# A change to a kernel

A Trainium2 kernel in Tile. Each change is traced through the code before it is run; then its result is given, and at the end why.

## The inputs

From the reference program:

~~~python
kernel_name = 'mk_gnn_resnorm_d2_gnn_r8_10e588'
~~~

The reference program's inputs, by name, type and shape:

~~~text
x: float32 [2500, 256]
src: int32 [82500]
dst: int32 [82500]
edge_type_8: int32 [82500]
edge_weight1: float32 [82500, 1]
L0_gnn_basis: float32 [2, 8, 256, 256]
L0_gnn_coeff: float32 [2, 8, 8]
L0_gnn_bias: float32 [2, 256]
L1_gnn_W_in: float32 [256, 256]
L1_gnn_b_in: float32 [256]
L1_gnn_W_agg: float32 [3, 256, 256]
L1_gnn_W_self: float32 [3, 256, 256]
L1_gnn_b_hid: float32 [3, 256]
L1_gnn_W_out: float32 [256, 256]
L1_gnn_b_out: float32 [256]
~~~

## The kernel

This version passes the check below.

~~~python
import math
from contextlib import ExitStack
import numpy as np
import concourse.bass as bass
import concourse.tile as tile
from concourse import mybir
from concourse._compat import with_exitstack
F32 = mybir.dt.float32
F16 = mybir.dt.float16
I32 = mybir.dt.int32
AF = mybir.ActivationFunctionType
OP = mybir.AluOpType
AX = mybir.AxisListType
PSUM = bass.MemoryType.PSUM
DRAM = bass.MemoryType.DRAM
P = 128
N = 2500
E = 82500
D = 256
R = 8
B = 8
EPS = 1e-5
NCH = -(-E // P)
LAST = E - (NCH - 1) * P
NT = -(-N // P)
TRI = [(0, 7), (2, 12), (5, 16)]
QUI = [(0, 7), (2, 12), (5, 16), (9, 20), (12, 25)]
TW, QW = 16, 25
NTRI, NQUI = NCH // 3, NCH // 5
assert NTRI * 3 == NCH and NQUI * 5 == NCH
GT = 8
NG = -(-NTRI // GT)
NPAD = N + 28
DB = 512
NDB = -(-N // DB)
SC = 32.0
SW = 256.0
MARGIN = 4.8
GA = 15
SA = 8
GAP = 24
LAGA = 26
PARTS = [(0, 6), (6, 12), (12, 16)]
BATCH = [(264, 17), (456, 13), (592, 5)]
def rows_of(t):
    return min(P, N - t * P)
def group_tiles():
    mean = E / N
    def dev(e):
        t = e / E
        return MARGIN * math.sqrt((E - N) * t * (1 - t)) + 40
    lo, hi = [], []
    for g in range(NG):
        e0, e1 = g * GT * 3 * P, min((g + 1) * GT * 3 * P, E) - 1
        lo.append(max(0, math.floor((e0 - dev(e0)) / mean) - 1) // P)
        hi.append((min(N, math.ceil((e1 + dev(e1)) / mean) + 2) - 1) // P)
    return lo, hi
TLO, THI = group_tiles()
NB = len(TRI) + len(QUI) + 1
def shape_constants():
    g = np.arange(NCH) // (GT * 3)
    crow = np.stack([np.array(TLO)[g] * P, np.array(THI)[g] * P])
    p = np.arange(P)
    ccol = np.concatenate([(p % TW)[:, None], (p[:, None] % 16 == np.arange(16)[None, :])], 1)
    cmax = np.array([b for _, b in TRI] + [b for _, b in QUI] + [P])
    cmin = np.array([a for a, _ in TRI] + [a for a, _ in QUI] + [0])
    return crow.astype(np.float32), ccol.astype(np.float32), np.concatenate([cmin, cmax]).astype(np.float32)
def bcast_rows(ap, n):
    return bass.AP(tensor=ap.tensor, offset=ap.offset, ap=[[0, P], [1, n]])
class Steps:
    def __init__(self):
        self.work = {}
        self.now = -1
    def at(self, step, fn, *args):
        assert step > self.now
        self.work.setdefault(step, []).append((fn, args))
    def run_until(self, step):
        while self.now < step:
            self.now += 1
            for fn, args in self.work.pop(self.now, ()):
                fn(*args)
def layernorm(nc, pool, y, n, eps):
    st = pool.tile([P, nc.vector.BN_STATS_DIM], F32, name="st")
    nc.vector.bn_stats(st[:n], y[:n])
    mv = pool.tile([P, nc.vector.BN_AGGR_DIM], F32, name="mv")
    nc.vector.bn_aggr(mv[:n], st[:n])
    sd = pool.tile([P, 1], F32, name="sd")
    nc.scalar.activation(sd[:n], mv[:n, 1:2], AF.Sqrt, bias=eps[:n])
    nc.vector.reciprocal(sd[:n], sd[:n])
    nc.vector.tensor_scalar(y[:n], y[:n], mv[:n, 0:1], sd[:n], op0=OP.subtract, op1=OP.mult)
def general(ctx, tc, x, srcT, dstT, etT, nrmT, basis, coeff, bias, w_in, b_in, w_agg, w_self, b_hid,
            w_out, b_out, out, x_d, h_d, x1_d):
    nc = tc.nc
    one = ctx.enter_context(tc.tile_pool(name="g_one", bufs=1))
    two = ctx.enter_context(tc.tile_pool(name="g_two", bufs=2))
    ps_s = ctx.enter_context(tc.tile_pool(name="g_ps_s", bufs=1, space=PSUM))
    ps_o = ctx.enter_context(tc.tile_pool(name="g_ps_o", bufs=1, space=PSUM))
    H = NT // 2
    iota = one.tile([P, H * P], F32, name="g_iota")
    nc.gpsimd.iota(iota, pattern=[[1, H * P]], base=0, channel_multiplier=0,
                   allow_small_or_imprecise_dtypes=True)
    iop = one.tile([P, 1], F32, name="g_iop")
    nc.gpsimd.iota(iop, pattern=[[0, 1]], base=0, channel_multiplier=1,
                   allow_small_or_imprecise_dtypes=True)
    ident = one.tile([P, P], F32, name="g_ident")
    nc.vector.tensor_scalar(ident, iota[:, :P], iop, None, op0=OP.is_equal)
    eps = one.tile([P, 1], F32, name="g_eps")
    nc.vector.memset(eps, EPS)
    zero = one.tile([P, 2 * D], F32, name="g_zero")
    nc.vector.memset(zero, 0.0)
    ones = one.tile([P, D], F32, name="g_ones")
    nc.vector.memset(ones, 1.0)
    src = one.tile([P, NCH], I32, name="g_src")
    nc.sync.dma_start(src, srcT)
    rel = one.tile([P, NCH], I32, name="g_rel")
    nc.sync.dma_start(rel, etT)
    dst_i = one.tile([P, NCH], I32, name="g_dsti")
    nc.sync.dma_start(dst_i, dstT)
    nrm = one.tile([P, NCH], F32, name="g_nrm")
    nc.sync.dma_start(nrm, nrmT)
    dst = one.tile([P, NCH], F32, name="g_dst")
    nc.vector.tensor_copy(dst, dst_i)
    srcf = one.tile([P, NCH], F32, name="g_srcf")
    nc.vector.tensor_copy(srcf, src)
    srcr = one.tile([P, NCH], I32, name="g_srcr")
    nc.vector.tensor_scalar(srcr, src, float(R), None, op0=OP.mult)
    nc.vector.tensor_add(rel, srcr, rel)
    W0 = one.tile([P, 2, 2, R, D], F32, name="g_W0")
    cb = one.tile([P, B, 2, R], F32, name="g_cb")
    for b in range(B):
        nc.sync.dma_start(cb[:, b], bcast_rows(coeff[16 * b], 2 * R).rearrange("p (l r) -> p l r", l=2))
    for l in range(2):
        for h in range(2):
            for b in range(B):
                bs = two.tile([P, D], F32, name="g_bs")
                nc.sync.dma_start(bs, basis[l, b, h * P:(h + 1) * P])
                for r in range(R):
                    if b == 0:
                        nc.vector.tensor_scalar(W0[:, l, h, r], bs, cb[:, b, l, r:r + 1], None, op0=OP.mult)
                    else:
                        nc.vector.scalar_tensor_tensor(W0[:, l, h, r], bs, cb[:, b, l, r:r + 1], W0[:, l, h, r],
                                                       op0=OP.mult, op1=OP.add)
    mats = [w_in] + [w[l] for l in range(3) for w in (w_agg, w_self)] + [w_out]
    W1 = one.tile([P, len(mats), 2, D], F32, name="g_W1")
    for k, m in enumerate(mats):
        nc.sync.dma_start(W1[:, k], m.rearrange("(h p) o -> p h o", p=P))
    rows = [bias[0], bias[1], b_in, b_hid[0], b_hid[1], b_hid[2], b_out]
    bb = one.tile([P, len(rows), D], F32, name="g_bb")
    for k, m in enumerate(rows):
        nc.sync.dma_start(bb[:, k], bcast_rows(m, D))
    deg = one.tile([P, NT], F32, name="g_deg")
    def transposed(y, n):
        pt = ps_o.tile([P, 2, P], F32, name="g_pt")
        for f in range(2):
            nc.tensor.transpose(pt[:, f, :n], y[:n, f * P:(f + 1) * P], ident[:n, :n])
        yT = two.tile([P, 2, P], F32, name="g_yT")
        nc.vector.tensor_copy(yT[:, :, :n], pt[:, :, :n])
        return yT
    def segment_sum(table, ix, seg, weights, finish):
        for half in range(2):
            acc = ps_s.tile([P, H // 2, 2 * D], F32, name="g_acc")
            for k in range(H // 2):
                nc.tensor.matmul(acc[:, k], zero[:, :P], zero, start=True, stop=False, skip_group_check=True)
            def chunk(c, n):
                m = two.tile([P, 3], F32, name="g_m")
                nc.vector.tensor_scalar(m[:n, 0:1], seg[:n, c], -float(half * H * P), None, op0=OP.add)
                if weights:
                    nc.vector.tensor_copy(m[:n, 1:2], nrm[:n, c])
                else:
                    nc.vector.memset(m[:n, 1:2], 1.0)
                v = ones
                if table is not None:
                    o = two.tile([P, 1], I32, name="g_o")
                    nc.vector.tensor_copy(o[:n], ix[:n, c])
                    v = two.tile([P, D], F32, name="g_v")
                    nc.gpsimd.indirect_dma_start(
                        out=v[:n], out_offset=None, in_=table,
                        in_offset=bass.IndirectOffsetOnAxis(ap=o[:n, 0:1], axis=0))
                S = two.tile([P, H, P], F32, name="g_S")
                nc.vector.tensor_scalar(S[:n].rearrange("p a b -> p (a b)"), iota[:n], m[:n, 0:1], m[:n, 1:2],
                                        op0=OP.is_equal, op1=OP.mult)
                for k in range(H):
                    nc.tensor.matmul(acc[:, k // 2, (k % 2) * D:(k % 2 + 1) * D], S[:n, k], v[:n],
                                     start=False, stop=False, skip_group_check=True)
            with tc.For_i(0, NCH - 1, 1) as i:
                chunk(bass.ds(i, 1), P)
            chunk(slice(NCH - 1, NCH), LAST)
            for k in range(H):
                finish(half * H + k, acc[:, k // 2, (k % 2) * D:(k % 2 + 1) * D])
    def project(h):
        for t in range(NT):
            n = rows_of(t)
            y = two.tile([P, D], F32, name="g_y")
            nc.sync.dma_start(y[:n], h[t * P:t * P + n])
            yT = transposed(y, n)
            xr = two.tile([P, R, D], F32, name="g_xr")
            for r in range(0, R, 2):
                po = ps_o.tile([P, 2, D], F32, name="g_po")
                for q in range(2):
                    for f in range(2):
                        nc.tensor.matmul(po[:n, q], yT[:, f, :n], W0[:, layer, f, r + q], start=(f == 0), stop=(f == 1))
                nc.scalar.copy(xr[:n, r:r + 2], po[:n])
            nc.sync.dma_start(x_d[t * P:t * P + n], xr[:n])
    def product(ins, n, b):
        po = ps_o.tile([P, D], F32, name="g_pm")
        for k, (yT, m) in enumerate(ins):
            for f in range(2):
                nc.tensor.matmul(po[:n], yT[:, f, :n], W1[:, m, f], start=(k + f == 0),
                                 stop=(k == len(ins) - 1 and f == 1))
        z = two.tile([P, D], F32, name="g_z")
        nc.vector.tensor_add(z[:n], po[:n], bb[:n, b])
        return z
    def end_rel(t, acc):
        n = rows_of(t)
        y = two.tile([P, D], F32, name="g_y")
        nc.vector.tensor_add(y[:n], acc[:n], bb[:n, layer])
        if layer == 0:
            nc.scalar.activation(y[:n], y[:n], AF.Relu)
            nc.sync.dma_start(h_d[0][t * P:t * P + n], y[:n])
            return
        xt = two.tile([P, D], F32, name="g_xt")
        nc.sync.dma_start(xt[:n], x[t * P:t * P + n])
        nc.vector.tensor_add(y[:n], y[:n], xt[:n])
        layernorm(nc, two, y, n, eps)
        nc.sync.dma_start(x1_d[t * P:t * P + n], y[:n])
        z = product([(transposed(y, n), 0)], n, 2)
        nc.sync.dma_start(h_d[1][t * P:t * P + n], z[:n])
    for layer in range(2):
        project(h_d[0] if layer else x)
        segment_sum(x_d.rearrange("n r o -> (n r) o"), rel, dst, True, end_rel)
    def end_degree(t, acc):
        nc.vector.tensor_scalar(deg[:, t:t + 1], acc[:, 0:1], 1.0, None, op0=OP.max)
    segment_sum(None, None, srcf, False, end_degree)
    nc.vector.reciprocal(deg, deg)
    def end_mean(t, acc):
        n = rows_of(t)
        y = two.tile([P, D], F32, name="g_y")
        nc.vector.tensor_scalar(y[:n], acc[:n], deg[:n, t:t + 1], None, op0=OP.mult)
        aT = transposed(y, n)
        xt = two.tile([P, D], F32, name="g_xt")
        nc.sync.dma_start(xt[:n], h_d[(layer + 1) % 2][t * P:t * P + n])
        hT = transposed(xt, n)
        z = product([(aT, 1 + 2 * layer), (hT, 2 + 2 * layer)], n, 3 + layer)
        nc.scalar.activation(z[:n], z[:n], AF.Relu)
        if layer < 2:
            nc.sync.dma_start(h_d[layer % 2][t * P:t * P + n], z[:n])
            return
        q = product([(transposed(z, n), 7)], n, 6)
        xt = two.tile([P, D], F32, name="g_xt")
        nc.sync.dma_start(xt[:n], x1_d[t * P:t * P + n])
        nc.vector.tensor_add(q[:n], q[:n], xt[:n])
        layernorm(nc, two, q, n, eps)
        nc.sync.dma_start(out[t * P:t * P + n], q[:n])
    for layer in range(3):
        segment_sum(h_d[(layer + 1) % 2], dst_i, srcf, False, end_mean)
@with_exitstack
def gnn_kernel(ctx, tc, x, srcT, dstT, etT, nrmT, dst3, dst5, dst5q, dstk, crow, ccol, cbnd,
               basis, coeff, bias, w_in, b_in, w_agg, w_self, b_hid, w_out, b_out, out):
    nc = tc.nc
    ctx.enter_context(tc.manual_schedule())
    dram = ctx.enter_context(tc.tile_pool(name="dram", bufs=1, space=DRAM))
    wr_d = dram.tile([2, 2, R, D, D], F16, name="wr_d")
    h1_d = dram.tile([N, D], F32, name="h1_d")
    x1_d = dram.tile([N, D], F32, name="x1_d")
    h2_d = dram.tile([N, D], F32, name="h2_d")
    xr_d = dram.tile([N, R, D], F32, name="xr_d")
    part_d = dram.tile([NDB, 2, P, DB], F32, name="part_d")
    ideg_d = dram.tile([1, N], F32, name="ideg_d")
    fl = ctx.enter_context(tc.tile_pool(name="fl", bufs=1, side="right"))
    NF = 2 * NT + 2 * NB + 1
    ok = fl.tile([P, NF], F32, name="ok")
    bad = fl.tile([P, 1], I32, name="bad")
    with ExitStack() as fast:
        fast_path(fast, tc, x, srcT, dstT, etT, nrmT, dst3, dst5, dst5q, dstk, crow, ccol, cbnd,
                  basis, coeff, bias, w_in, b_in, w_agg, w_self, b_hid, w_out, b_out, out,
                  wr_d, h1_d, x1_d, part_d, ideg_d, ok)
    with tc.tile_pool(name="end", bufs=1) as end, tc.tile_pool(name="ps_end", bufs=1, space=PSUM) as ps_end:
        one = end.tile([P, P], F32, name="one")
        nc.vector.memset(one, 1.0)
        s = end.tile([P, 1], F32, name="s")
        nc.vector.reduce_sum(s, ok, axis=AX.X)
        ps = ps_end.tile([P, 1], F32, name="ps")
        nc.tensor.matmul(ps, one, s, start=True, stop=True)
        nc.vector.tensor_scalar(bad, ps, float(2 * N + P * 2 * NB + NDB), None, op0=OP.not_equal)
    v = nc.values_load(bad[0:1, 0:1], min_val=0, max_val=1)
    with tc.If(v > 0):
        with ExitStack() as gctx:
            general(gctx, tc, x, srcT, dstT, etT, nrmT, basis, coeff, bias, w_in, b_in, w_agg, w_self, b_hid,
                    w_out, b_out, out, xr_d, [h1_d, h2_d], x1_d)
def fast_path(ctx, tc, x, srcT, dstT, etT, nrmT, dst3, dst5, dst5q, dstk, crow, ccol, cbnd,
              basis, coeff, bias, w_in, b_in, w_agg, w_self, b_hid, w_out, b_out, out,
              wr_d, h1_d, x1_d, part_d, ideg_d, ok):
    nc = tc.nc
    keep = ctx.enter_context(tc.tile_pool(name="keep", bufs=1, side="right"))
    AT = keep.tile([P, NT, NPAD], F16, name="AT")
    ATz = AT.rearrange("p a b -> p (a b)").bitcast(F32)
    const = ctx.enter_context(tc.tile_pool(name="const", bufs=1))
    l0 = ctx.enter_context(ExitStack())
    edge = l0.enter_context(tc.tile_pool(name="edge", bufs=1))
    idx = edge.tile([P, NCH], I32, name="idx")
    HEAD = 48
    nc.sync.dma_start(idx[:, :HEAD], srcT[:, :HEAD])
    ident = const.tile([P, P], F32, name="ident")
    iota = const.tile([P, P], F32, name="iota")
    nc.gpsimd.iota(iota, pattern=[[1, P]], base=0, channel_multiplier=0,
                   allow_small_or_imprecise_dtypes=True)
    iop = const.tile([P, 1], F32, name="iop")
    nc.gpsimd.iota(iop, pattern=[[0, 1]], base=0, channel_multiplier=1,
                   allow_small_or_imprecise_dtypes=True)
    ccs = const.tile([P, 17], F32, name="ccs")
    eps = const.tile([P, 1], F32, name="eps")
    ones = const.tile([P, P], F16, name="ones")
    id16 = const.tile([P, P], F16, name="id16")
    one_r = const.tile([1, P], F32, name="one_r")
    gpool = l0.enter_context(tc.tile_pool(name="gpool", bufs=GA + 2))
    spool = l0.enter_context(tc.tile_pool(name="spool", bufs=SA + 4))
    apool = l0.enter_context(tc.tile_pool(name="apool", bufs=2))
    rpool = l0.enter_context(tc.tile_pool(name="rpool", bufs=2))
    ps_a = l0.enter_context(tc.tile_pool(name="ps_a", bufs=2, space=PSUM))
    ps_t = l0.enter_context(tc.tile_pool(name="ps_t", bufs=1, space=PSUM))
    ps_acc = l0.enter_context(tc.tile_pool(name="ps_acc", bufs=3, space=PSUM))
    nrm = edge.tile([P, NCH], F32, name="nrm")
    key = edge.tile([P, NCH], F32, name="key")
    bk = edge.tile([P, NG], F32, name="bk")
    bias_r = edge.tile([1, 2, D], F32, name="bias_r")
    W = edge.tile([P, 2, 2, R, D], F16, name="W")
    l01 = ExitStack()
    build = l01.enter_context(tc.tile_pool(name="build", bufs=1))
    bwork = l01.enter_context(tc.tile_pool(name="bwork", bufs=8))
    ps_b = l01.enter_context(tc.tile_pool(name="ps_b", bufs=2, space=PSUM))
    iota16 = build.tile([P, NT * 13], F16, name="iota16")
    nc.gpsimd.iota(iota16, pattern=[[1, NT * 13]], base=0, channel_multiplier=0,
                   allow_small_or_imprecise_dtypes=True)
    sl = build.tile([P, NCH], F32, name="sl")
    keyA = build.tile([P, NCH], F32, name="keyA")
    bq = build.tile([1, NQUI], I32, name="bq")
    bmx = build.tile([P, NB], F32, name="bmx")
    bmn = build.tile([P, NB], F32, name="bmn")
    gathered = {}
    def gather(layer, c, table):
        n = P if c < NCH - 1 else LAST
        g = gpool.tile([P, D], F32, name="g")
        nc.gpsimd.indirect_dma_start(
            out=g[:n], out_offset=None, in_=table,
            in_offset=bass.IndirectOffsetOnAxis(ap=idx[:n, c:c + 1], axis=0))
        gathered[layer, c] = g
    for c in range(GA):
        gather(0, c, x)
    steps = Steps()
    prep_ctx = ExitStack()
    prep = prep_ctx.enter_context(tc.tile_pool(name="prep", bufs=1))
    ti = prep.tile([P, NCH], I32, name="ti")
    tj = prep.tile([P, NCH], I32, name="tj")
    tb = prep.tile([P, NCH], I32, name="tb")
    rel3 = prep.tile([P, NCH], F32, name="rel3")
    def keys(c0, c1):
        s = slice(c0, c1)
        nc.sync.dma_start(ti[:, s], dstT[:, s])
        nc.sync.dma_start(tb[:, s], bcast_rows(dst3[c0:c1], c1 - c0))
        nc.sync.dma_start(tj[:, s], etT[:, s])
        nc.sync.dma_start(nrm[:, s], nrmT[:, s])
        if c0:
            nc.sync.dma_start(idx[:, s], srcT[:, s])
    def keys_1(c0, c1):
        s = slice(c0, c1)
        nc.vector.tensor_sub(rel3[:, s], ti[:, s], tb[:, s])
        for j, (a, b) in enumerate(TRI):
            s = slice(c0 + j, c1, 3)
            nc.vector.tensor_scalar(key[:, s], tj[:, s], float(b - a), float(a), op0=OP.mult, op1=OP.subtract)
        s = slice(c0, c1)
        nc.vector.tensor_add(key[:, s], key[:, s], rel3[:, s])
    keys(0, HEAD)
    nc.sync.dma_start(ccs, ccol)
    nc.vector.tensor_scalar(ident, iota, iop, None, op0=OP.is_equal)
    nc.vector.tensor_copy(id16, ident)
    keys_1(0, HEAD)
    nc.vector.memset(eps, EPS)
    nc.vector.memset(ones, 1.0)
    nc.vector.memset(one_r, 1.0)
    nc.vector.memset(ok, 0.0)
    cf = prep.tile([P, 2, R], F32, name="cf")
    nc.scalar.dma_start(cf.rearrange("p l r -> p (l r)"), coeff)
    mix = prep.tile([P, 2, R, 16], F32, name="mix")
    nc.vector.tensor_mul(mix, cf[:, :, :, None].to_broadcast([P, 2, R, 16]),
                         ccs[:, None, None, 1:17].to_broadcast([P, 2, R, 16]))
    def w_load(l, q):
        bs = prep.tile([P, 2, D], F32, name="bs", bufs=4)
        nc.sync.dma_start(bs, basis[l].rearrange("b (i k) o -> (b i) k o", k=16)[:, 2 * q:2 * q + 2])
        return bs
    def w_mix(l, q, bs, pool, name):
        wo = prep.tile([P, 2, 2, D], F16, name="wo", bufs=2)
        pw = pool.tile([P, 2, D], F32, name=name)
        nc.tensor.matmul(pw, mix[:, l].rearrange("p r i -> p (r i)"), bs, start=True, stop=True)
        nc.scalar.mul(wo[:, 0], pw, SW)
        nc.vector.scalar_tensor_tensor(wo[:, 1], pw, SW, wo[:, 0], op0=OP.mult, op1=OP.subtract)
        nc.scalar.dma_start(wr_d[l].rearrange("t r (i k) o -> (r i) t k o", k=16)[:, :, 2 * q:2 * q + 2], wo)
    def load_w(l):
        for t in range(2):
            for h in range(2):
                nc.sync.dma_start(W[:, t, h], wr_d[l, t, :, h * P:(h + 1) * P].rearrange("r p o -> p r o"))
    bss = [w_load(0, q) for q in range(4)]
    keys(HEAD, NCH)
    def w_first(q):
        w_mix(0, q, bss[q], ps_b, "pb")
        if q < 4:
            bss.append(w_load(0, q + 4))
        if q == 7:
            load_w(0)
    for q in range(8):
        steps.at(3 + 2 * q, w_first, q)
    tk = prep.tile([P, NG], I32, name="tk")
    def keys_2():
        keys_1(HEAD, NCH)
    def keys_3():
        nc.sync.dma_start(tk, dstk)
        nc.sync.dma_start(tb, bcast_rows(dst5, NCH))
        nc.sync.dma_start(bq, dst5q)
        nc.sync.dma_start(bias_r, bias[None])
    def keys_4():
        nc.vector.tensor_scalar(tj, idx, 127, None, op0=OP.bitwise_and)
        nc.vector.tensor_copy(sl, tj)
        nc.vector.tensor_scalar(tj, idx, 7, None, op0=OP.logical_shift_right)
        nc.vector.tensor_sub(rel3, ti, tb)
        for j, (a, b) in enumerate(QUI):
            s = slice(j, NCH, 5)
            nc.vector.tensor_scalar(keyA[:, s], tj[:, s], float(b - a), float(a), op0=OP.mult, op1=OP.subtract)
        nc.vector.tensor_add(keyA, keyA, rel3)
        nc.vector.tensor_copy(bk, tk)
        nc.vector.tensor_scalar(bk, bk, ccs[:, 0:1], None, op0=OP.add)
    def check_row(row):
        nc.sync.dma_start(tb if row is dst3 else tb.bitcast(F32), bcast_rows(row, NCH))
    def check(k, m, k_max=None, k_min=None):
        for j in range(m):
            v = rel3[:, j:NCH:m]
            if k_max is not False:
                nc.vector.tensor_reduce(bmx[:, k + j:k + j + 1], v, axis=AX.X, op=OP.max)
            if k_min is not False:
                nc.vector.tensor_reduce(bmn[:, k + j:k + j + 1], v, axis=AX.X, op=OP.min)
    def checks(k):
        if k == 0:
            check(3, 5)
            check_row(dst3)
        elif k == 1:
            nc.vector.tensor_sub(rel3, ti, tb)
            check(0, 3)
            check_row(crow[0])
        elif k == 2:
            nc.vector.tensor_sub(rel3, ti, tb.bitcast(F32))
            check(8, 1, k_max=False)
            check_row(crow[1])
        elif k == 3:
            nc.vector.tensor_sub(rel3, ti, tb.bitcast(F32))
            check(8, 1, k_min=False)
            bnd = prep.tile([P, 2 * NB], F32, name="bnd")
            nc.sync.dma_start(bnd, bcast_rows(cbnd, 2 * NB))
            nc.vector.tensor_tensor(ok[:, 2 * NT:2 * NT + NB], bmn, bnd[:, :NB], op=OP.is_ge)
            nc.vector.tensor_tensor(ok[:, 2 * NT + NB:2 * NT + 2 * NB], bmx, bnd[:, NB:], op=OP.is_lt)
    NZ = NT * NPAD // 2
    ZA = 16
    def zero(k):
        n = NZ // ZA
        (nc.vector.memset(ATz[:, k * n:(k + 1) * n], 0.0) if k % 3 == 2 else
         nc.scalar.memzero(ATz[:, k * n:(k + 1) * n]))
    for k in range(ZA):
        steps.at(1 + 2 * k, zero, k)
    steps.at(4, keys_2)
    steps.at(8, keys_3)
    steps.at(20, keys_4)
    w2 = []
    for q in range(8):
        t = 24 * (q + 7) + 13
        steps.at(t - 6, lambda q=q: w2.append(w_load(1, q)))
        steps.at(t, lambda q=q: w_mix(1, q, w2[q], ps_t, "pt"))
    for k in range(4):
        steps.at(400 + 8 * k, checks, k)
    steps.at(430, prep_ctx.close)
    pbs, ohs_, ohd_ = {}, {}, {}
    def count_hot(c):
        n = P if c < NCH - 1 else LAST
        a, b = QUI[c % 5]
        w = b - a
        ohs_[c] = ohs = bwork.tile([P, P], F16, name="ohs")
        nc.vector.tensor_scalar(ohs[:n], iota16[:n, :P], sl[:n, c:c + 1], None, op0=OP.is_equal)
        ohd_[c] = ohd = bwork.tile([P, NT * 13], F16, name="ohd")
        nc.vector.tensor_scalar(ohd[:n, :NT * w], iota16[:n, :NT * w], keyA[:n, c:c + 1], None, op0=OP.is_equal)
    def count_mm(c):
        n = P if c < NCH - 1 else LAST
        q, j = divmod(c, 5)
        a, b = QUI[j]
        if j == 0:
            pbs[q] = ps_b.tile([P, NT, QW], F32, name="pb")
        nc.tensor.matmul(pbs[q][:, :, a:b], ohs_.pop(c)[:n],
                         ohd_.pop(c)[:n, :NT * (b - a)].rearrange("p (s d) -> p s d", s=NT),
                         start=(j == 0), stop=(j == 4), skip_group_check=True)
    def count_add(q):
        v = nc.vector.value_load(bq[0:1, q:q + 1], min_val=0, max_val=N)
        s = AT[:, :, bass.ds(v, QW)]
        nc.vector.tensor_add(s, s, pbs.pop(q))
    for c in range(NCH):
        steps.at(c + LAGA, count_hot, c)
        steps.at(c + LAGA + 3, count_mm, c)
        if c % 5 == 4:
            steps.at(c + LAGA + 5, count_add, c // 5)
    tiles_of, first_group, last_group = [], {}, {}
    for g in range(NG):
        tiles_of.append(range(TLO[g], THI[g] + 1))
        for t in tiles_of[-1]:
            first_group.setdefault(t, g)
            last_group[t] = g
    def l0_layer(layer, s0, table, finalize):
        acc, agg, S_, psA_ = {}, {}, {}, {}
        def hot(c):
            n = P if c < NCH - 1 else LAST
            a, b = TRI[c % 3]
            S_[c] = S = spool.tile([P, R * 11], F32, name="S")
            nc.vector.tensor_scalar(S[:n, :R * (b - a)], iota[:n, :R * (b - a)], key[:n, c:c + 1],
                                    nrm[:n, c:c + 1], op0=OP.is_equal, op1=OP.mult)
        def scatter(c):
            n = P if c < NCH - 1 else LAST
            k, j = divmod(c, 3)
            a, b = TRI[j]
            g, bank, bt = k // GT, k // 2, k % 2
            if k % GT == 0 and j == 0:
                agg[g] = apool.tile([P, 2, 2 * R, P], F16, name="agg")
            if bt == 0 and j == 0:
                psA_[bank] = ps_a.tile([P, 2 * R, 2 * TW], F32, name="psA")
            G, S = gathered.pop((layer, c)), S_.pop(c)
            for h in range(2):
                nc.tensor.matmul(psA_[bank][:, h * R:(h + 1) * R, bt * TW + a:bt * TW + b], G[:n, h * P:(h + 1) * P],
                                 S[:n, :R * (b - a)].rearrange("p (r d) -> p r d", r=R),
                                 start=(bt == 0 and j == 0 and h == 0), stop=(j == 2), skip_group_check=True)
            if j == 2 and (bt == 1 or k == NTRI - 1):
                o = (k % GT - bt) * TW
                hi, lo = [agg[g][:, q, :, o:o + (bt + 1) * TW] for q in range(2)]
                ps = psA_.pop(bank)[:, :, :(bt + 1) * TW]
                nc.scalar.mul(hi, ps, SC)
                nc.vector.scalar_tensor_tensor(lo, ps, SC, hi, op0=OP.mult, op1=OP.subtract)
        def transform(g, part, m, st):
            if part == 0:
                st["pt"] = ps_t.tile([P, D], F32, name="pt")
            for i in range(part * 4, part * 4 + 4):
                for q, t in ((0, 0), (0, 1), (1, 0)):
                    nc.tensor.matmul(st["pt"][:m], agg[g][:, q, i, :m], W[:, t, i // R, i % R],
                                     start=(i == 0 and q == t), stop=(i == 2 * R - 1 and q == 1))
            if part == 3:
                agg.pop(g)
        def select(g, m, st):
            for t in tiles_of[g]:
                st[t] = sel = rpool.tile([P, P], F32, name="sel", bufs=3)
                nc.vector.tensor_scalar(sel[:m], iota[:m], bk[:m, g:g + 1], -float(P * t),
                                        op0=OP.subtract, op1=OP.is_equal)
        def rows(g, m, st):
            st["rows"] = rpool.tile([P, D], F32, name="rows", bufs=3)
            nc.scalar.mul(st["rows"][:m], st["pt"][:m], 1.0 / (SC * SW))
        def spread(g, m, st):
            for t in tiles_of[g]:
                if g == first_group[t]:
                    acc[t] = ps_acc.tile([P, D], F32, name="acc")
                    nc.tensor.matmul(acc[t], one_r, bias_r[:, layer], start=True, stop=False)
                nc.tensor.matmul(acc[t], st[t][:m], st["rows"][:m], start=False, stop=(g == last_group[t]))
        for c in range(NCH):
            s = s0 + c
            if c + GA < NCH:
                steps.at(s, gather, layer, c + GA, table)
            if c + SA < NCH:
                steps.at(s, hot, c + SA)
            steps.at(s, scatter, c)
        end = 0
        for g in range(NG):
            m = min(GT, NTRI - g * GT) * TW
            e = s0 + min((g + 1) * GT * 3, NCH) - 1
            if g == 0 and layer == 0:
                e += 8
            st = {}
            for part in range(4):
                steps.at(e + 5 + part, transform, g, part, m, st)
            steps.at(e + 6, select, g, m, st)
            steps.at(e + 9, rows, g, m, st)
            steps.at(e + 11, spread, g, m, st)
            for t in tiles_of[g]:
                if g == last_group[t]:
                    end = max(end, finalize(e + 12, t, acc))
        return hot, end
    def finish_1(s, t, acc):
        n = rows_of(t)
        def a():
            h = rpool.tile([P, D], F32, name="rows", bufs=3)
            nc.scalar.activation(h[:n], acc.pop(t)[:n], AF.Relu)
            nc.sync.dma_start(h1_d[t * P:t * P + n], h[:n])
        steps.at(s, a)
        return s
    hot, end1 = l0_layer(0, 0, x, finish_1)
    for c in range(SA):
        hot(c)
    S1 = NCH + GAP
    assert end1 < S1 - 2
    steps.run_until(end1)
    hp = ctx.enter_context(tc.tile_pool(name="hp", bufs=1, side="right"))
    hl = [hp.tile([P, NT, 2, D], F16, name="hl0"), None]
    bh = hp.tile([P, 3, 2], F32, name="bh")
    Wm = [hp.tile([P, 2, 2, 2, D], F16, name="Wm0"), None]
    l02 = ExitStack()
    env = {}
    def open_2():
        l01.close()
        env["one"] = l02.enter_context(tc.tile_pool(name="l02a", bufs=1))
        env["work"] = l02.enter_context(tc.tile_pool(name="work", bufs=2))
        env["ps_m"] = l02.enter_context(tc.tile_pool(name="ps_m", bufs=1, space=PSUM))
        env["ps_p"] = l02.enter_context(tc.tile_pool(name="ps_p", bufs=1, space=PSUM))
        env["Win"] = Win = env["one"].tile([P, 2, D], F32, name="Win")
        nc.sync.dma_start(Win, w_in.rearrange("(h p) o -> p h o", p=P))
        env["bin"] = bin_r = env["one"].tile([1, D], F32, name="bin_r")
        nc.sync.dma_start(bin_r, b_in[None])
        env["bo"] = bo_bc = env["one"].tile([P, D], F32, name="bo_bc")
        nc.sync.dma_start(bo_bc, bcast_rows(b_out, D))
    def layernorm(pool, y, n, okc, low):
        st = pool.tile([P, nc.vector.BN_STATS_DIM], F32, name="st")
        nc.vector.bn_stats(st[:n], y[:n])
        mv = pool.tile([P, nc.vector.BN_AGGR_DIM], F32, name="mv")
        nc.vector.bn_aggr(mv[:n], st[:n])
        sd = pool.tile([P, 1], F32, name="sd")
        nc.scalar.activation(sd[:n], mv[:n, 1:2], AF.Sqrt, bias=eps[:n])
        nc.vector.tensor_scalar(ok[:n, okc:okc + 1], mv[:n, 1:2], 2.0 ** -10 if low else 1e30, None,
                                op0=OP.is_gt if low else OP.is_lt)
        def rest():
            nc.vector.reciprocal(sd[:n], sd[:n])
            nc.vector.tensor_scalar(y[:n], y[:n], mv[:n, 0:1], sd[:n], op0=OP.subtract, op1=OP.mult)
        return rest
    def finish_2(s, t, acc):
        n = rows_of(t)
        d0 = t * P
        st = {}
        def fetch():
            st["x"] = xt = env["work"].tile([P, D], F32, name="xt")
            nc.sync.dma_start(xt[:n], x[d0:d0 + n])
        def a():
            work = env["work"]
            st["y"] = y = work.tile([P, D], F32, name="y")
            nc.vector.tensor_add(y[:n], acc.pop(t)[:n], st["x"][:n])
            st["ln"] = layernorm(work, y, n, t, True)
        def b():
            st["ln"]()
        def c():
            st["pT"] = pT = env["ps_m"].tile([P, 2, P], F32, name="pm")
            for f in range(2):
                nc.tensor.transpose(pT[:, f, :n], st["y"][:n, f * P:(f + 1) * P], ident[:n, :n])
        def d():
            st["xT"] = xT = env["work"].tile([P, 2, P], F32, name="xT")
            nc.scalar.copy(xT[:, :, :n], st["pT"][:, :, :n])
        def e():
            st["ph"] = ph = env["ps_m"].tile([P, D], F32, name="pm")
            nc.tensor.matmul(ph[:n], one_r[:, :n], env["bin"], start=True, stop=False)
            for f in range(2):
                nc.tensor.matmul(ph[:n], st["xT"][:, f, :n], env["Win"][:, f], start=False, stop=(f == 1))
        def f():
            nc.scalar.mul(hl[0][:n, t, 0], st["ph"][:n], SC)
        def g():
            nc.vector.scalar_tensor_tensor(hl[0][:n, t, 1], st["ph"][:n], SC, hl[0][:n, t, 0],
                                           op0=OP.mult, op1=OP.subtract)
        def end():
            nc.vector.tensor_add(st["y"][:n], st["y"][:n], env["bo"][:n])
            nc.sync.dma_start(x1_d[d0:d0 + n], st["y"][:n])
        for (t0, t1), (start, _) in zip(PARTS, BATCH):
            assert not t0 <= t < t1 or s + 6 < S1 + start, (t, s + 6 - S1)
        steps.at(s - 3, fetch)
        for k, fn in enumerate((a, b, c, d, e, f, g, end)):
            steps.at(s + k, fn)
        return s + 7
    def flip(i, j0):
        js = range(j0, min(j0 + 4, NT))
        ni, nj = rows_of(i), min(4 * P, N - j0 * P)
        px = env["ps_p"].tile([P, 2, 4, P], F16, name="pp")
        for k, j in enumerate(js):
            n = rows_of(j)
            nc.tensor.transpose(px[:n, 0, k, :ni], AT[:ni, i, j * P:j * P + n], id16[:ni, :ni])
            if j != i:
                nc.tensor.transpose(px[:ni, 1, k, :n], AT[:n, j, i * P:i * P + ni], id16[:n, :n])
        full = nj // P
        if full:
            nc.scalar.copy(AT[:, j0:j0 + full, i * P:i * P + ni], px[:, 0, :full, :ni])
        if nj % P:
            n = nj % P
            nc.scalar.copy(AT[:n, j0 + full, i * P:i * P + ni], px[:n, 0, full, :ni])
        o = P if i == j0 else 0
        if nj > o:
            nc.scalar.copy(AT[:ni, i, j0 * P + o:j0 * P + nj],
                           px[:ni, 1].rearrange("p k n -> p (k n)")[:, o:nj])
    def degree(j):
        d0, w = j * DB, min(DB, N - j * DB)
        pd = env["ps_m"].tile([P, DB], F32, name="pm")
        for s in range(NT):
            nc.tensor.matmul(pd[:, :w], ones, AT[:, s, d0:d0 + w], start=(s == 0), stop=(s == NT - 1))
        dg = env["work"].tile([P, DB], F32, name="old")[:1]
        nc.scalar.copy(dg[:, :w], pd[:1, :w])
        nc.vector.tensor_scalar(dg[:, :w], dg[:, :w], 1.0, None, op0=OP.max)
        mx = env["work"].tile([1, 1], F32, name="mx")
        nc.vector.tensor_reduce(mx, dg[:, :w], axis=AX.X, op=OP.max)
        okd = env["work"].tile([1, 1], F32, name="okd")
        nc.vector.tensor_scalar(okd, mx, 2048.0, None, op0=OP.is_lt)
        c = 2 * NT + 2 * NB
        nc.vector.tensor_add(ok[:1, c:c + 1], ok[:1, c:c + 1], okd)
        nc.vector.reciprocal(dg[:, :w], dg[:, :w])
        nc.sync.dma_start(ideg_d[:, d0:d0 + w], dg[:, :w])
    def early(b, u):
        j, h = divmod(u, 2)
        d0, w = j * DB, min(DB, N - j * DB)
        t0, t1 = PARTS[b]
        st = {}
        def mm(ts, first, last):
            if first:
                st["p"] = env["ps_p"].tile([P, DB], F32, name="pp")
                if b:
                    st["old"] = env["work"].tile([P, DB], F32, name="old")
                    nc.sync.dma_start(st["old"][:, :w], part_d[j, h, :, :w])
            for t in ts:
                for q in range(2):
                    nc.tensor.matmul(st["p"][:, :w], hl[0][:, t, q, h * P:(h + 1) * P], AT[:, t, d0:d0 + w],
                                     start=(t == t0 and q == 0), stop=(t == t1 - 1 and q == 1))
        def fin():
            new = st["old"] if b else env["work"].tile([P, DB], F32, name="old")
            if b:
                nc.vector.tensor_add(new[:, :w], st["p"][:, :w], new[:, :w])
            else:
                nc.vector.tensor_copy(new[:, :w], st["p"][:, :w])
            nc.sync.dma_start(part_d[j, h, :, :w], new[:, :w])
        s, gap = BATCH[b]
        s += S1 + u * gap
        half = (t0 + t1) // 2
        steps.at(s, mm, range(t0, half), True, False)
        steps.at(s + 1, mm, range(half, t1), False, True)
        steps.at(s + 3, fin)
    steps.at(NCH + LAGA + 8, open_2)
    def split_w(pool, name, m, dst, bufs=2):
        wt = pool.tile([P, 2 * D], F32, name=name, bufs=bufs).rearrange("p (h o) -> p h o", h=2)
        nc.sync.dma_start(wt, m.rearrange("(h p) o -> p h o", p=P))
        nc.scalar.mul(dst[:, 0], wt, SW)
        nc.vector.scalar_tensor_tensor(dst[:, 1], wt, SW, dst[:, 0], op0=OP.mult, op1=OP.subtract)
    def scale_bias():
        with nc.allow_non_contiguous_dma(reason="bias vectors by partition"):
            nc.sync.dma_start(bh, b_hid.rearrange("l (h p) -> p l h", p=P))
        nc.vector.tensor_scalar(bh, bh, SC, None, op0=OP.mult)
    steps.at(S1 + 42, scale_bias)
    for k, m in enumerate((w_self[0], w_agg[0])):
        steps.at(S1 + 30 + 6 * k, lambda k=k, m=m: split_w(env["work"], "old", m, Wm[0][:, k]))
    s = S1 + 16
    for i in range(NT):
        for j0 in range(i, NT, 4):
            steps.at(s, flip, i, j0)
            s += 4
    assert s <= S1 + BATCH[0][0]
    for j in range(NDB):
        steps.at(S1 + 24 * (10 + j) + 20, degree, j)
    for b in range(len(PARTS)):
        for u in range(2 * NDB):
            early(b, u)
    load_w(1)
    for c in range(GA):
        gather(1, c, h1_d)
    hot, end2 = l0_layer(1, S1, h1_d, finish_2)
    for c in range(SA):
        hot(c)
    steps.run_until(max(end2, max(steps.work)))
    l02.close()
    l0.close()
    lp = ctx.enter_context(tc.tile_pool(name="lp", bufs=1))
    lw = ctx.enter_context(tc.tile_pool(name="lw", bufs=2))
    ps_g = ctx.enter_context(tc.tile_pool(name="ps_g", bufs=2, space=PSUM))
    ps_w = ctx.enter_context(tc.tile_pool(name="ps_w", bufs=2, space=PSUM))
    ps_x = ctx.enter_context(tc.tile_pool(name="ps_x", bufs=2, space=PSUM))
    hl[1] = lp.tile([P, NT, 2, D], F16, name="hl1")
    Wm[1] = lp.tile([P, 5, 2, 2, D], F16, name="Wm1")
    hT = lp.tile([P, 2, 2, NT * P], F16, name="hT")
    more_w = [w_self[1], w_agg[1], w_self[2], w_agg[2], w_out]
    def weights(k):
        return Wm[0][:, k] if k < 2 else Wm[1][:, k - 2]
    def first_hT(t):
        n = rows_of(t)
        px = ps_x.tile([P, 2, 2, P], F16, name="px")
        for q in range(2):
            for f in range(2):
                nc.tensor.transpose(px[:, q, f, :n], hl[0][:n, t, q, f * P:(f + 1) * P], id16[:n, :n])
        (nc.scalar.copy if t % 2 else nc.vector.tensor_copy)(hT[:, :, :, t * P:t * P + n], px[:, :, :, :n])
    class Block:
        def __init__(self, l, d0, w):
            self.l, self.d0, self.w = l, d0, w
            self.first = PARTS[-1][1] if l == 0 else 0
            self.tiles = range(d0 // P, -(-(d0 + w) // P))
        def fetch(self):
            w, d0 = self.w, self.d0
            self.idg = lw.tile([P, DB], F32, name="idg")
            nc.sync.dma_start(self.idg[:, :w], bcast_rows(ideg_d[0, d0:d0 + w], w))
            self.old = []
            if self.l == 0:
                for h in range(2):
                    old = lw.tile([P, DB], F32, name="tmp", bufs=5)
                    nc.sync.dma_start(old[:, :w], part_d[d0 // DB, h, :, :w])
                    self.old.append(old)
            self.x1 = {}
        def fetch_x1(self):
            if self.l == 2:
                for t in self.tiles:
                    n = rows_of(t)
                    self.x1[t] = xr = lw.tile([P, DB], F32, name="tmp", bufs=5)[:, :D]
                    nc.sync.dma_start(xr[:n], x1_d[t * P:t * P + n])
        def aggregate(self, ss):
            if ss[0] == self.first:
                self.pg = ps_g.tile([P, 2, DB], F32, name="pg")
            for s in ss:
                k = rows_of(s)
                for h in range(2):
                    for q in range(2):
                        nc.tensor.matmul(self.pg[:, h, :self.w], hl[self.l % 2][:k, s, q, h * P:(h + 1) * P],
                                         AT[:k, s, self.d0:self.d0 + self.w],
                                         start=(s == self.first and q == 0), stop=(s == NT - 1 and q == 1))
        def mean(self):
            w = self.w
            self.agh = lw.tile([P, 2, 2, DB], F16, name="agh")
            ags = []
            for h in range(2):
                ags.append(lw.tile([P, DB], F32, name="ag"))
                ag = ags[h][:, :w]
                if self.old:
                    nc.vector.tensor_add(ag, self.pg[:, h, :w], self.old[h][:, :w])
                    nc.vector.tensor_mul(ag, ag, self.idg[:, :w])
                else:
                    nc.vector.tensor_mul(ag, self.pg[:, h, :w], self.idg[:, :w])
                nc.scalar.copy(self.agh[:, 0, h, :w], ag)
            for h in range(2):
                nc.vector.tensor_sub(self.agh[:, 1, h, :w], ags[h][:, :w], self.agh[:, 0, h, :w])
        def weigh(self, o):
            l, w, s = self.l, self.w, slice(self.d0, self.d0 + self.w)
            pw = ps_w.tile([P, DB], F32, name="pw")
            k = 0
            for mat, mov in ((2 * l, hT[:, :, :, s]), (2 * l + 1, self.agh[:, :, :, :w])):
                for f in range(2):
                    for a, b in ((0, 0), (0, 1), (1, 0)):
                        nc.tensor.matmul(pw[:, :w], weights(mat)[:, a, f, o * P:(o + 1) * P], mov[:, b, f],
                                         start=(k == 0), stop=(k == 11))
                        k += 1
            h32 = lw.tile([P, DB], F32, name="h32")
            nc.scalar.activation(h32[:, :w], pw[:, :w], AF.Relu, bias=bh[:, l, o:o + 1], scale=1.0 / SW)
            self.h32 = getattr(self, "h32", []) + [h32]
        def store_h(self):
            w, s = self.w, slice(self.d0, self.d0 + self.w)
            for o in range(2):
                nc.scalar.copy(hT[:, 0, o, s], self.h32[o][:, :w])
                nc.vector.tensor_sub(hT[:, 1, o, s], self.h32[o][:, :w], hT[:, 0, o, s])
        def turn(self, t):
            n = rows_of(t)
            if self.l < 2:
                px = ps_x.tile([P, 2, 2, P], F16, name="px")
                for q in range(2):
                    for f in range(2):
                        nc.tensor.transpose(px[:n, q, f], hT[:, q, f, t * P:t * P + n], id16)
                (nc.scalar.copy if t % 2 else nc.vector.tensor_copy)(
                    hl[(self.l + 1) % 2][:n, t], px[:n].rearrange("p q f n -> p q (f n)"))
                return
            px = ps_x.tile([P, D], F32, name="px")
            k = 0
            for f in range(2):
                for a, b in ((0, 0), (1, 0), (0, 1)):
                    nc.tensor.matmul(px[:n], hT[:, a, f, t * P:t * P + n], weights(6)[:, b, f],
                                     start=(k == 0), stop=(k == 5))
                    k += 1
            xr = self.x1[t]
            nc.vector.scalar_tensor_tensor(xr[:n], px[:n], 1.0 / (SC * SW), xr[:n], op0=OP.mult, op1=OP.add)
            layernorm(lw, xr, n, NT + t, False)()
            nc.sync.dma_start(out[t * P:t * P + n], xr[:n])
    blocks = [Block(l, d0, min(DB, N - d0)) for l in range(3) for d0 in range(0, N, DB)]
    blocks[-1:] = [Block(2, 2048, 256), Block(2, 2304, 128), Block(2, 2432, N - 2432)]
    blocks[0].fetch()
    def weigh_0(bl):
        bl.fetch_x1()
        bl.weigh(0)
    def weigh_1(bl):
        bl.weigh(1)
        bl.store_h()
    def follow(bl):
        return [lambda: weigh_0(bl), lambda: weigh_1(bl)] + [lambda t=t: bl.turn(t) for t in bl.tiles]
    first = blocks[:NDB]
    for t in first[0].tiles:
        first_hT(t)
    for j, bl in enumerate(first):
        blocks[j + 1].fetch()
        bl.aggregate(range(bl.first, NT))
        if j + 1 < NDB:
            for t in first[j + 1].tiles:
                first_hT(t)
        bl.mean()
        ws = follow(first[j - 1])[:2] if j >= 1 else [None] * 2
        ts = follow(first[j - 2])[2:] if j >= 2 else [None] * 4
        for fn in (ws[0], ts[0], ts[1], ws[1], ts[2], ts[3]):
            if fn:
                fn()
        split_w(lw, "tmp", more_w[j], Wm[1][:, j], 5)
    side = follow(first[3])[2:] + follow(first[4])
    after = {10: [2, 2, 1, 1, 0, 1, 1, 2, 0, 0], 6: [0, 1, 1, 0, 1, 1, 1, 1, 0, 0]}
    for i in range(NDB, len(blocks)):
        bl = blocks[i]
        if i + 1 < len(blocks):
            blocks[i + 1].fetch()
        counts = after.get(len(side), [0] + [1] * 9)
        for k in range(NT // 2):
            bl.aggregate(range(2 * k, 2 * k + 2))
            for _ in range(counts[k]):
                if side:
                    side.pop(0)()
        assert not side
        bl.mean()
        side = follow(bl)
    for fn in side:
        fn()
_INS = ['L0_gnn_basis', 'L0_gnn_coeff', 'L0_gnn_bias', 'L1_gnn_W_in', 'L1_gnn_b_in', 'L1_gnn_W_agg',
        'L1_gnn_W_self', 'L1_gnn_b_hid', 'L1_gnn_W_out', 'L1_gnn_b_out']
def kernel(**inputs):
    import concourse.bacc as _bacc
    import concourse.tile as _tile
    from concourse import mybir as _mybir
    from concourse.bass_utils import run_bass_kernel_spmd as _run
    nc = _bacc.Bacc("TRN2", target_bir_lowering=False, num_devices=1)
    arrays, args = {}, []
    def give(name, a):
        a = np.ascontiguousarray(a)
        arrays[f"in_{name}_dram"] = a
        args.append(nc.dram_tensor(f"in_{name}_dram", a.shape, _mybir.dt.from_np(a.dtype), kind="ExternalInput").ap())
    def columns(name, fill):
        a = np.asarray(inputs[name]).reshape(E)
        if fill:
            a = np.concatenate([a, np.repeat(a[-1:], NCH * P - E)])
        else:
            a = np.pad(a, (0, NCH * P - E))
        return a.reshape(NCH, P)
    give("x", inputs["x"])
    dst = columns("dst", True)
    give("src", columns("src", False).T)
    give("dst", dst.T)
    give("edge_type_8", columns("edge_type_8", False).T)
    give("edge_weight1", columns("edge_weight1", False).T)
    first = dst[:, 0]
    give("dst3", np.repeat(first[::3], 3))
    give("dst5", np.repeat(first[::5], 5))
    give("dst5q", first[::5][None])
    tri = np.concatenate([first[::3], np.repeat(first[-1:], NG * GT - NTRI)])
    give("dstk", np.repeat(tri.reshape(NG, GT), TW, axis=1).T)
    for name, a in zip(("crow", "ccol", "cbnd"), shape_constants()):
        give(name, a)
    for name in _INS:
        a = np.asarray(inputs[name])
        if name == 'L0_gnn_coeff':
            a = np.repeat(a.transpose(2, 0, 1).reshape(B, 2 * R), 16, axis=0)
        give(name, a)
    o = nc.dram_tensor("out_0_dram", (N, D), F32, kind="ExternalOutput").ap()
    with _tile.TileContext(nc) as tc:
        gnn_kernel(tc, *args, o)
    r = _run(nc, [arrays], core_ids=[0])
    return r.results[0]["out_0_dram"]
~~~

## The check

Each version is built for the chip and then run in the instruction-level simulator with its race detector on. The run must end, and the outputs must be finite and agree with the reference within bounds. A version can fail by a data race, a semaphore race, a deadlock, NaN or inf, wrong values, a read of memory that it has not written, or a refusal by the build. The simulator fills memory that was never written with NaN and refuses most reads of bytes that still belong to an earlier tile. Tile gives a tile its slot at its first write; tiles of one tag take their slots in the order in which the code first writes them, while other ready work may be reordered; a deadlock over slots is found when the kernel is built.

## Change 1, to the kernel above

~~~diff
--- before.py
+++ after.py
@@ -661,11 +661,11 @@
             nc.vector.tensor_add(st["y"][:n], st["y"][:n], env["bo"][:n])
             nc.sync.dma_start(x1_d[d0:d0 + n], st["y"][:n])
         for (t0, t1), (start, _) in zip(PARTS, BATCH):
-            assert not t0 <= t < t1 or s + 6 < S1 + start, (t, s + 6 - S1)
+            assert not t0 <= t < t1 or s + 11 < S1 + start, (t, s + 11 - S1)
         steps.at(s - 3, fetch)
-        for k, fn in enumerate((a, b, c, d, e, f, g, end)):
+        for k, fn in zip((0, 1, 5, 6, 7, 9, 10, 11), (a, b, c, d, e, f, g, end)):
             steps.at(s + k, fn)
-        return s + 7
+        return s + 11
     def flip(i, j0):
         js = range(j0, min(j0 + 4, NT))
         ni, nj = rows_of(i), min(4 * P, N - j0 * P)
@@ -749,7 +749,7 @@
             s += 4
     assert s <= S1 + BATCH[0][0]
     for j in range(NDB):
-        steps.at(S1 + 24 * (10 + j) + 20, degree, j)
+        steps.at(S1 + 24 * (10 + j) + 23, degree, j)
     for b in range(len(PARTS)):
         for u in range(2 * NDB):
             early(b, u)
~~~

### Trace

1. The diff in order.
   - The assert in `finish_2` now compares `s + 11` with the start of each batch that reads `hl[0]`.
   - The eight stages a..end move from offsets 0..7 to 0, 1, 5, 6, 7, 9, 10, 11. They touch tags `y`, `st`, `mv`, `sd`, `xT` (work, bufs 2), `pm` (ps_m, bufs 1), `hl[0]` and `x1_d`.
   - The return becomes `s + 11`, which feeds `end2`.
   - `degree` moves from +20 to +23. It touches `pm`, `old`, `mx`, `okd`, `ok` and `ideg_d`.

2. Constants: NCH=645, NTRI=215, NG=27, S1=669. For a full group, s = S1+24(g+1)-1+12 = S1+24(g+1)+11. Modulo 24 the stages fall at a 11, b 12, c 16, d 17, e 18, f 20, g 21, end 22, with fetch at 8. The span of 15 steps is below 24, so consecutive groups do not overlap.

3. Does the build-time assert still hold?
   - Tile 5: TLO[8]=5 (node 723) and TLO[9]=6 (816), so the last group is 8, s=S1+227, and 238 < 264.
   - Tile 11: TLO[16]=11 (1467) and TLO[17]=12 (1560), so s=S1+419, and 430 < 456.
   - Tile 15: TLO[22]=15 (2029) and TLO[23]=16 (2124), so s=S1+563, and 574 < 592.

   Each batch's first `mm` therefore follows the `g` that writes the low half of its `hl[0]` tiles.

4. Can `degree` take `pm` while `ph` still awaits its readers? That would put PE behind `g` on VectorE, while degree's own VectorE operations stood ahead of `g`: a cycle. `degree` runs at S1+263, 287, 311, 335 and 359, residue 23. The last `ph` reader, `g`, is at residue 21, and the next `pT` is at least 17 steps after `degree`. `pd` is read by `nc.scalar.copy(dg...)` in degree's own step. No `pm` tile is open when `pd` is allocated.

5. Do two tiles finish in one group? TLO advances about 95 nodes per group late in the list (2029, 2124, 2219, 2314, 2410), under one tile. TLO[24]=17, TLO[25]=18 and TLO[26]=18, so tiles 18 and 19 both end in group 26. There e=S1+644 and s=S1+656.

6. Trace of that pair on `pm` with one slot: c18, c19 at 661; d18, d19 at 662; e18, e19 at 663; f18, f19 at 665; g18, g19 at 666. PE c19 waits for d18, which needs only c18. PE e18 waits for d19. PE e19 waits for f18 and g18, which need only e18. The widened gap between e19 and g18 would be dangerous if a VectorE or ScalarE instruction there needed a PE instruction behind e19. The candidates are early `fin`, last at S1+592+45+3=640; `scatter`, last at 644; `transform` 649..652; `rows` 653; `spread` 655; `degree`, last at 359. None falls in 661..667. The queue order equals that of the old offsets, so the wait graph of this pair is unchanged and acyclic.

7. Single tiles, middle trip: other work now sits between e and f. `e` waits for `d` and the previous `pm` reader, both earlier in program order. `flip` uses `pp`, not `pm`. An early `fin` in the gap waits for `mm` on PE, and that `mm` waits for nothing later than itself. Every edge points backward.

8. Other tags: `y` of 18 and 19 live together from 656 to 667 in two slots. `sd` and `mv` end at b, while `xT` lives from 662 to 663, two tiles in two slots. For `old`, `degree` at 335 meets early `fin` of M=332. `degree` was registered first, and batch 0 allocates `old` only inside `fin`, so two slots suffice. `split_w` runs at S1+30 and S1+36, well apart from these.

9. Data for the moved `degree`: flips number 60, four steps apart from S1+16, the last at S1+252. `degree` from 263 thus reads a finished `AT`. `ideg_d` is read only by the blocks after `run_until`. `end` still adds `bo` to `y` after `c` has transposed it.

10. Tail: `run_until(max(end2, ...))` with end2=S1+667 executes the last `end` before `l02.close()`. No stage is left unrun, and `x1_d` has all its rows before `fetch_x1`.

11. Weighing: the riskiest new access is `degree`'s `pd` in the single `pm` slot, closed by residue 23 against `g` at 21. Next is the 18/19 pair, closed by the empty steps 661..667. No arithmetic changes. The forecast is a pass.

Verdict before the run: it passes the check (chance of passing: 93 in 100).

### Result

The version passed the check.

## Why change 1 passed

A near version deadlocked:

~~~text
DeadlockException: Deadlock detected!
Tile pm_15847 (needed by I-15848, InstMatmult from kernel.py::692) is waiting for a slot of tag 'pm' (without tag= or offset=, a tile's tag is its name) of pool 'ps_m' (bufs=1); all of that tag's slots are held by pm_15835.
Tile g_15896 (needed by I-15899, InstDMACopy from kernel.py::343) is waiting for a slot of tag 'g' (without tag= or offset=, a tile's tag is its name) of pool 'gpool' (bufs=17); all of that tag's slots are held by g_15640, g_15666, g_15687, g_15714, g_15726, g_15734, g_15746, g_15768, g_15779, g_15787, g_15795, g_15803, g_15814, g_15826, g_15839, g_15878, g_15887.
[cut]
~~~

From that version to this one:

~~~diff
--- before.py
+++ after.py
@@ -750,5 +750,5 @@
     assert s <= S1 + BATCH[0][0]
     for j in range(NDB):
-        steps.at(S1 + 24 * (10 + j) + 20, degree, j)
+        steps.at(S1 + 24 * (10 + j) + 23, degree, j)
     for b in range(len(PARTS)):
         for u in range(2 * NDB):
~~~

The place most likely to break is the single slot of tag `pm` (`ps_m`, `bufs=1`), shared by `pT`, `ph` and degree's `pd`.

With the new offsets, tile 6 ends in group 9 (`TLO[9]`=6, `TLO[10]`=7), so s=S1+251: `e` writes `ph` at S1+258, `f` reads it at S1+260, `g` at S1+261.

The near version ran `degree` for j=0 at S1+260. `degree` is registered before `l0_layer(1, ...)`, so it comes ahead of `f` in that step. Its matmul needs the slot that `ph` holds until `f` and `g` have read it. But `nc.scalar.copy(dg[:, :w], pd[:1, :w])` stands before `f` on ScalarE, and the `tensor_scalar` on `dg` before `g` on VectorE. Under `manual_schedule` the written order holds, so that is a cycle. The message shows an `InstMatmult` at line 692 waiting for `pm` held by another `pm`. Counted from the hunk header of change 1, line 692 is degree's matmul, so the waiting tile is `pd`; by the steps above, the holder is tile 6's `ph`. The full `g` tag is likely a consequence: PE stalls and scatters stop releasing gathers.

`+ 23` places `degree` at S1+263, after `g`. In the kernel before the change, `g` ran at s+6=S1+257, ahead of `degree` at S1+260. The rule comes from the code and the message.

On a chip. No chip run of this version is shown, and a pass in the simulator leaves that open.

The trace in hindsight. The forecast was right. Step 4 decided it: it names the cycle that the near version met, PE waiting for `ph`'s readers while degree's own VectorE work stands ahead of `g`, and closes it with residue 23 against 21. It leaves out the matching ScalarE edge, degree's copy ahead of `f`. Recounted: batch margins 238<264, 430<456, 574<592; 60 flips, last at S1+252; tiles 18 and 19 both at S1+656; degree at S1+335 beside the `fin` of the unit started at S1+332. The pass settles the doubts over the 18/19 pair and the `old` slots for this build.

To carry over. When stages of a hand-ordered pipeline are spread out, recompute for every other user of a one-slot tag whether it is now issued between a tile's write and its last reader, counting registration order within an equal step.
